# A change to a kernel

A Trainium2 kernel in raw Bass. Each change is traced through the code before it is run; then its result is given, and at the end why.

## The inputs

From the reference program:

~~~python
kernel_name = 'mk_gnn_resnorm_d4_gnn_r32_f0f7fb'
~~~

The reference program's inputs, by name, type and shape:

~~~text
x: float32 [3125, 64]
src: int32 [103125]
dst: int32 [103125]
edge_attr_3: float32 [103125, 3]
edge_attr_32: float32 [103125, 32]
edge_attr_64: float32 [103125, 64]
edge_weight: float32 [103125]
L0_gnn_w_proj: float32 [4, 64, 64]
L0_gnn_radial_score: float32 [4, 64]
L0_gnn_tangential_score: float32 [4, 64]
L0_gnn_radial_distance_scale: float32 []
L0_gnn_w_out: float32 [64, 64]
L1_gnn_w_l: float32 [3, 64, 64]
L1_gnn_b_l: float32 [3, 64]
L1_gnn_w_r: float32 [3, 64, 64]
L1_gnn_gamma: float32 [3, 64]
L1_gnn_beta: float32 [3, 64]
L1_gnn_w_res: float32 [64, 64]
L1_gnn_b_res: float32 [64]
L1_gnn_w_fc: float32 [64, 64]
L1_gnn_b_fc: float32 [64]
L2_gnn_WQ: float32 [64, 64]
L2_gnn_bQ: float32 [64]
L2_gnn_WK: float32 [64, 64]
L2_gnn_bK: float32 [64]
L2_gnn_WV: float32 [64, 64]
L2_gnn_bV: float32 [64]
L2_gnn_WO: float32 [64, 64]
L2_gnn_bO: float32 [64]
L2_gnn_We1: float32 [32, 32]
L2_gnn_be1: float32 [32]
L2_gnn_We2: float32 [32, 8]
L2_gnn_be2: float32 [8]
~~~

## The kernel

This version passes the check below. Parts that the changes do not touch are left out, as marked.

~~~python
import concourse.bass as bass
from concourse import mybir
from contextlib import ExitStack, contextmanager
F32 = mybir.dt.float32
BF16 = mybir.dt.bfloat16
F8 = mybir.dt.float8e4
F16 = mybir.dt.float16
I32 = mybir.dt.int32
ALU = mybir.AluOpType
ACT = mybir.ActivationFunctionType
AX = mybir.AxisListType.X
RMAX = bass.bass_isa.ReduceOp.max
P = 128
N, E, F = 3125, 103125, 64
NW = 25
NP = NW * P
FULLW, RESTW = N // P, N % P
H0, H2, DK = 4, 8, 8
# ... lines 19 to 24 left out
TILES = -(-E // P)
TAIL0 = TILES * P - E
G = 3
TURN = 2 * G
TT = TILES + TURN
CH = -(-TT // P)
HW = 2 * NW
Q, QN = 4, 16
KEY = NW * QN
BATCH = 2048
# ... lines 35 to 40 stand in the diff
HALF = Q * QN
COUNTS = NW * NP // 2
# ... lines 43 to 47 left out
BANK = 512
class Phase:
# ... lines 50 to 54 left out
    def __exit__(self, *a):
        done = self.ctx.__exit__(*a)
# ... lines 57 to 60 left out
    def sb(self, name, shape, dt=F32):
        return self.ctx.enter_context(self.nc.sbuf_tensor(f"{self.name}_{name}", shape, dt))
    def ps(self, name, shape, dt=F32):
        return self.ctx.enter_context(self.nc.psum_tensor(f"{self.name}_{name}", shape, dt))
    def sem(self, name):
        self.sems.append(self.nc.alloc_semaphore(f"{self.name}_{name}"))
        return self.sems[-1]
class Borrowed(Phase):
    def __init__(self, nc, name, flat, start=0):
        super().__init__(nc, name)
        self.flat, self.at = flat, start
    def sb(self, name, shape, dt=F32):
        halves = 1 if dt in (BF16, F16) else 2
        n = halves
        for s in shape[1:]:
            n *= s
        ap = self.flat[0:shape[0], self.at:self.at + n]
        self.at += (n + 31) // 32 * 32
        assert self.at <= NW * NP
        if dt != BF16:
            ap = ap.bitcast(dt)
        if len(shape) == 3:
            ap = ap.rearrange("p (a b) -> p a b", b=shape[2])
        if len(shape) == 4:
            ap = ap.rearrange("p (a b c) -> p a b c", b=shape[2], c=shape[3])
        return ap
class Chain:
    def __init__(self, eng, sem, base=0):
        self.eng, self.sem, self.n, self.base = eng, sem, 0, base
# ... lines 90 to 97 left out
def node_linear(nc, ph, tag, src, weights, fin, fout, bias, dst, scale=None):
# ... lines 99 to 104 left out
        s_staged, s_turned_ps, s_turned, s_out_ps, s_out = (
            ph.sem(n) for n in ("s_staged", "s_turned_ps", "s_turned", "s_out_ps", "s_out"))
# ... lines 107 to 166 left out
def build(nc, a, out):
    with Phase(nc, "all") as whole:
        sb, sem = whole.sb, whole.sem
# ... lines 170 to 172 left out
        table_kv = dram("table_kv", [NP, 2 * F])
# ... lines 174 to 181 left out
        dst_kept = dram("dst_kept", [P, TT])
# ... lines 183 to 187 left out
        flat = arena[:, :]
# ... lines 189 to 191 left out
        spare = Borrowed(nc, "spare", flat, COUNTS)
        parts0 = spare.sb("parts0", [P, NW * 2, 3, TAN], BF16)
        tans = spare.sb("tans", [P, HW + 3, TAN])
        scaled = tans[:, 0:HW, :].rearrange("p (k w) c -> p k w c", k=2)
        this_block = spare.sb("this_block", [P, NW, P // 2], BF16)
        last_block = spare.sb("last_block", [P, NW, P // 2], BF16)
        this_count = this_block[:, :, :].rearrange("p c d -> p (c d)").bitcast(F8).rearrange("p (c d) -> p c d", d=P)
        last_count = last_block[:, :, :].rearrange("p c d -> p (c d)").bitcast(F8).rearrange("p (c d) -> p c d", d=P)
# ... lines 200 to 205 stand in the diff
        most = sb("most", [P, H0 * H2])
        def in_range(v, lo, hi, why):
            return nc.s_assert_within(v, lo, hi, skip_runtime_bounds_check_because=why)
        def least(eng, v, top):
# ... lines 210 to 215 stand in the diff
            return in_range(eng.snap(r), 0, 1, "a comparison")
# ... lines 217 to 222 stand in the diff
            code, why = load_word(eng, 0, col), "packed so by the first stage"
            cum = in_range(eng.snap(code & ((1 << TURN_BIT) - 1)), 0, NW * TILES, why)
            return cum, in_range(eng.snap(code >> TURN_BIT), 1, NW * TILES, why)
        def loop_windows(eng, body, before=None, after=None, again=None):
            with eng.Fori(0, NW) as w:
                code = eng.value_load(visits[0:1, 0, bass.ds(w, 1)], min_val=0, max_val=(1 << 31) - 1)
                why = "packed so by the first stage"
                lo = in_range(eng.snap(code & ((1 << TILE_BIT) - 1)), 0, TILES - 1, why)
                cum = in_range(eng.snap(code >> TILE_BIT), 0, NW * TILES, why)
                end = eng.value_load(visits[0:1, 1, bass.ds(w, 1)], min_val=1, max_val=NW * TILES)
# ... lines 233 to 267 left out
            src_i, dst_f = ph.sb("src_i", [P, TT], I32), ph.sb("dst_f", [P, TT])
# ... lines 269 to 280 left out
            idx = ph.sb(tag + "idx", [P, 1], I32)
            rows = ph.sb(tag + "rows", [P, F])
            rel = ph.sb(tag + "rel", [P, 1])
            into = ph.sb(tag + "into", [P, P])
            width = F if weights is None else A0 * F + A0 + 1
            values = ph.sb(tag + "values", [P, width])
            zeros = ph.sb(tag + "zeros", [P, BANK])
            with Phase(nc, tag) as px:
                acc = px.ps("acc", [P, 2 * BANK])
# ... lines 290 to 350 left out
            into = ph.sb(tag + "into", [P, P])
# ... lines 352 to 359 left out
                def match(dve, w, t, s, n):
                    dve.tensor_scalar(rel[:, :], dst_f[:, bass.ds(t, 1)],
                                      starts[:, bass.ds(w, 1)], None, ALU.subtract).then_inc(s, 1)
                    dve.wait_ge(s, n)
                    dve.tensor_scalar(into[:, :], iota[:, :], rel[:, 0:1], None, ALU.is_equal).then_inc(s, 1)
                    dve.wait_ge(s, n + 1)
# ... lines 366 to 403 left out
        with Phase(nc, "first") as first:
            src_i = first.sb("src_i", [P, TT], I32)
            dst_f = first.sb("dst_f", [P, TT])
            ramp = first.sb("ramp", [P, KEY], F16)
            places = first.sb("places", [P, P], BF16)
            nodes = first.sb("nodes", [P, P])
# ... lines 410 to 415 left out
            with Borrowed(nc, "setup", flat) as ph:
                x_in = ph.sb("x_in", [P, NW, F])
                lens = ph.sb("lens", [P, TT])
                with Borrowed(nc, "strips", flat, ph.at) as pt:
# ... lines 420 to 433 left out
                    sixes_i = pt.sb("sixes_i", [P, MOST_TURNS], I32)
                    sixes = pt.sb("sixes", [P, MOST_TURNS])
                    above = pt.sb("above", [P, NW, MOST_TURNS])
                    win = pt.sb("win", [P, 8, NW])
                    half = pt.sb("half", [P, 4, HW])
                    half_i = pt.sb("half_i", [P, 3, HW], I32)
                    lo_i = pt.sb("lo_i", [P, HW * Q], I32)
# ... lines 441 to 446 stand in the diff
                        pt.sem(n) for n in ("s_zero", "s_ld", "s_pool", "s_ch", "s_floats", "s_turned", "s_reach", "s_all",
                                            "s_copied", "s_kept", "s_tables"))
                    def rows_of(ap):
                        return ap.rearrange("p (c i) -> p c i", i=P)
                    with nc.Block() as block:
# ... lines 452 to 486 left out
                        def _(dve):
# ... lines 488 to 576 left out
                            step(dve.tensor_tensor(win[:, 1, :], win[:, 1, :], win[:, 0, :], ALU.subtract))
                            step(dve.tensor_scalar(win[:, 1, :], win[:, 1, :], 1.0, None, ALU.max))
                            step(dve.memset(win[:, 2, :], 1.0))
                            step(dve.tensor_tensor_scan(win[:, 3, :], win[:, 2, :], win[:, 1, :], 0.0, ALU.mult, ALU.add))
                            step(dve.tensor_tensor(win[:, 4, :], win[:, 3, :], win[:, 1, :], ALU.subtract))
                            step(dve.tensor_copy(win_i[:, 0, :], win[:, 0, :]))
                            step(dve.tensor_copy(win_i[:, 1:3, :], win[:, 3:5, :]))
# ... lines 584 to 589 stand in the diff
                            pe.wait_ge(s_pool, 8)
# ... lines 591 to 594 left out
                            last.then_inc(s_turned, 1)
                        @block.scalar
                        def _(act):
                            act.wait_ge(s_turned, 1)
                            act.copy(src_i[:, :], turn_ps[:, 0, 0:TT]).then_inc(s_copied, 1)
                            act.copy(dst_f[:, :], turn_ps[:, 1, 0:TT]).then_inc(s_copied, 1)
                            act.copy(lens[:, :], turn_ps[:, 2, 0:TT]).then_inc(s_copied, 1)
# ... lines 602 to 607 left out
                top = ph.sb("top", [P, 2, A0 + 1])
                top_all = ph.sb("top_all", [P, 2, A0 + 1])
                spread = ph.sb("spread", [P, A0 + 1])
                rows = ph.sb("rows", [P, NW, ROW0])
                factor_r = ph.sb("factor_r", [P, NW, H0])
                factor_t = ph.sb("factor_t", [P, NW, H0])
                s_ld, s_ch, s_less, s_exp, s_rows = (ph.sem(n) for n in ("s_ld", "s_ch", "s_less", "s_exp", "s_rows"))
# ... lines 615 to 638 left out
                with nc.Block() as block:
# ... lines 640 to 689 left out
                    def _(act):
                        act.wait_ge(s_less, 2)
                        act.activation(factor_r[:, :, :], logits[:, :, 0:H0], ACT.Exp).then_inc(s_exp, 1)
                        act.activation(factor_t[:, :, :], logits[:, :, H0:A0], ACT.Exp).then_inc(s_exp, 1)
                        act.activation(weight[:, :], lens[:, :], ACT.Exp).then_inc(s_exp, 1)
                        act.wait_ge(s_part, 1)
                        act.copy(head_part(0, 0), scaled[:, 0, :, :]).then_inc(s_cast, 1)
            with Phase(nc, "edges0") as ph:
                no_rows = ph.sb("no_rows", [P, P], F16)
                idx = ph.sb("idx", [P, 2 * TURN], I32)
                rows = ph.sb("rows", [P, 2 * TURN, ROW0])
# ... lines 701 to 707 stand in the diff
                most_new = ph.sb("most_new", [P, 4 * H2])
# ... lines 709 to 723 left out
                s_w, s_zero, s_strip, s_idx, s_seen, s_fro, s_into, s_half, s_landed = (
# ... lines 725 to 731 left out
                s_seen_dve, s_most_all = ph.sem("s_seen_dve"), ph.sem("s_most_all")
                s_less, s_parts = ph.sem("s_scaled_less"), ph.sem("s_parts_made")
                s_rows = [ph.sem(f"s_rows{g}") for g in range(4)]
# ... lines 735 to 998 left out
        def norm_group(step, dve, y, out, tmp, st, e, s_var, s_rstd, gamma=None):
# ... lines 1000 to 1012 left out
        ident16 = sb("ident16", [P, P], BF16)
# ... lines 1014 to 1204 left out
                    idx = ph.sb("idx", [P, 1], I32)
# ... lines 1206 to 1211 left out
                        ph.sem(n) for n in ("s_ld", "s_idx", "s_seen", "s_rows", "s_used", "s_ch", "s_neg", "s_zero"))
                    s_exp, s_ch2, s_ch3 = ph.sem("s_exp"), ph.sem("s_ch2"), ph.sem("s_ch3")
# ... lines 1214 to 1371 left out
        def slow_rounds(q3, norms):
            with Borrowed(nc, "slow", flat) as ph:
# ... lines 1374 to 1384 left out
                s_ld, s_ch, s_st = ph.sem("s_ld"), ph.sem("s_ch"), ph.sem("s_st")
# ... lines 1386 to 1457 left out
                s_ch, s_q = ph.sem("s_norms"), ph.sem("s_q")
                with nc.Block() as block:
                    @block.sync
                    def _(sp):
                        with nc.allow_non_contiguous_dma("table rows"):
                            sp.dma_start(by_node(table_kv), kv[:, :, :]).then_inc(s_st, 16)
                            sp.wait_ge(s_q, 1)
# ... lines 1465 to 1467 left out
                    def _(dve):
                        step = Chain(dve, s_ch)
                        dve.tensor_scalar(y[:, :, :], y[:, :, :], float(DK) ** -0.5, None, ALU.mult).then_inc(s_q, 1)
                        dve.wait_ge(s_q, 1)
# ... lines 1472 to 1475 left out
                        step(split_group(step, dve, q3[:, 0:NW, :, :], tmp[:, :, :], y[:, :, :]))
                wipe_counts(ph)
# ... lines 1478 to 1484 stand in the diff
                parts = ph.sb("parts", [P, NW, 3, F], BF16)
# ... lines 1486 to 1500 left out
                top = ph.sb("top", [P, 3 * H2])
# ... lines 1502 to 1505 left out
                half = ph.sb("half", [P, H2])
# ... lines 1507 to 1512 left out
                s_ld, s_x, s_init = ph.sem("s_weights"), ph.sem("s_x_kept"), ph.sem("s_init")
# ... lines 1514 to 1555 left out
                with nc.Block() as block:
                    @block.sync
                    def _(sp):
                        with nc.allow_non_contiguous_dma("rows"):
                            sp.dma_start(by_node(x_kept), x[:, :, :]).then_inc(s_x, 16)
                        for n, name in enumerate("QKVO"):
                            sp.dma_start(w_sq[0:F, n, :], a["L2_gnn_W" + name]).then_inc(s_ld, 16)
# ... lines 1563 to 1569 stand in the diff
                                sp.dma_start(by_node(table_q[g * U * P:(g + 1) * U * P]), kvq[:, g % 2, :, 0:F]).then_inc(s_kv_st[g % 2], 16)
                                sp.dma_start(by_node(table_kv[g * U * P:(g + 1) * U * P]), kvq[:, g % 2, :, F:3 * F]).then_inc(s_kv_st[g % 2], 16)
                        sp.wait_ge(s_kv_st[0], 32 * ((GR + 1) // 2))
                        sp.wait_ge(s_kv_st[1], 32 * (GR // 2))
                        sp.wait_ge(s_x, 48)
# ... lines 1575 to 1689 left out
                    def _(dve):
# ... lines 1691 to 1716 left out
                        def layer_norm(m):
                            r, g = divmod(m, GR)
                            dve.wait_ge(s_lin, m + 1)
                            of = dve.tensor_tensor(y[:, :, :], lin_view(0), each(r), ALU.add)
# ... lines 1721 to 1771 left out
                with nc.If(nc.values_load(flags[0:1, 1:2], min_val=0, max_val=1) > 0):
                    nc.all_engine_barrier()
                    slow_rounds(q3, norms)
                    s_again = ph.sem("s_tables_again")
                    with nc.Block() as block:
# ... lines 1777 to 1783 stand in the diff
                        @block.gpsimd
# ... lines 1785 to 1795 left out
            def attend(tag, clamped):
                with Phase(nc, tag) as ph:
                    src_i, dst_f = edge_src, edge_dst
# ... lines 1799 to 1809 stand in the diff
                    values = ph.sb("values", [P, 2, G, 2 * F + H2])
                    sums = ph.sb("sums", [P, F])
                    t_ps = ph.ps("t_ps", [P, 2, 2 * BANK], BF16)
                    q_ps = ph.ps("q_ps", [P, 2, BANK])
# ... lines 1814 to 1832 stand in the diff
                            pool.iota(nodes[:, :], [[1, P]], base=0, channel_multiplier=0,
# ... lines 1834 to 1904 stand in the diff
                                dve.wait_ge(s_biases[g], 16 * (v + 1))
                                dve.tensor_tensor(nine[:, :, :, DK], bias[:, g], lift[:, :].unsqueeze(1).broadcast_to([P, G, H2]),
                                                  ALU.add).then_inc(s_prod, 1)
                                dve.wait_ge(s_prod, k + 5)
                                dve.tensor_reduce(score[:, h].rearrange("p (j h) -> p j h", h=H2), nine, AX, ALU.add).then_inc(s_score, 1)
# ... lines 1910 to 1952 stand in the diff
                            act.sem_inc(s_sum_st, 16)
                            act.preload_act_table(ACT.Exp)
                            def copy_turned(v, g):
                                act.wait_ge(s_t, 4 * v + g + 3)
                                act.wait_ge(s_q, 4 * v + g + 1)
                                act.copy(into_t[:, g % 2], t_ps[:, g % 2, 0:G * P].rearrange("p (j n) -> p j n", n=P)).then_inc(s_tc, 1)
# ... lines 1959 to 1974 stand in the diff
                                act.wait_ge(s_free, w + 2)
                                act.dma_start(edge_sum[bass.ds(w, 1)].squeeze(0), sums[:, :]).then_inc(s_sum_st, 16)
# ... lines 1977 to 1991 stand in the diff
                                pe.wait_ge(s_tc, k + 1)
                                for j in range(G):
                                    for n in range(3):
                                        last = nc.tensor.matmul(q_ps[:, h, j * F:(j + 1) * F], into_t[:, h, j, :],
                                                                q3[:, bass.ds(w, 1), n, :].squeeze(1), start=(n == 0), stop=(n == 2))
                                last.then_inc(s_q, 1)
                            turn(0, 0)
# ... lines 1999 to 2020 stand in the diff
                with Borrowed(nc, "exact2", flat) as ph:
                    counts_to_dram(ph, True)
                    tables, iotas = edge_tables(ph), node_iota(ph)
                    src_i, dst_f = tables
                    score = ph.sb("score", [P, TT, H2])
                    bias = ph.sb("bias", [P, TT, H2])
                    idx = ph.sb("idx", [P, 2], I32)
# ... lines 2028 to 2031 left out
                    s_st, s_dst, s_idx, s_seen, s_k, s_q, s_used, s_steps, s_ld = (
                        ph.sem(n) for n in ("s_st", "s_dst", "s_idx", "s_seen", "s_k", "s_q", "s_used", "s_steps", "s_ld"))
# ... lines 2034 to 2091 left out
                low = ph.sb("low", [P, 3])
# ... lines 2093 to 2242 left out
                        total = pl.sb("total", [P, NW, F])
# ... lines 2244 to 2285 left out
~~~

## The check

Each version is built for the chip and then run in the instruction-level simulator with its race detector on. The run must end, and the outputs must be finite and agree with the reference within bounds. A version can fail by a data race, a semaphore race, a deadlock, NaN or inf, wrong values, a read of memory that it has not written, or a refusal by the build. The simulator fills memory that was never written with NaN and refuses most reads of bytes that still belong to an earlier tile.

## Change 1, to the kernel above

~~~diff
--- before.py
+++ after.py
@@ -35,6 +35,12 @@
 NB = -(-E // BATCH)
 TURN_BIT, TILE_BIT = 15, 10
 MOST_TURNS = -(-TILES // TURN)
+RUN_BIT, RUN = 15, 4
+FRONT = RUN * G
+GROUPS = -(-TILES // G)
+MOST_VISITS = NW * (GROUPS + RUN)
+THIRD, THIRD_BIT = 683, 11
+assert all(t * THIRD >> THIRD_BIT == t // G for t in range(TILES)) and MOST_VISITS < 1 << RUN_BIT
 assert NW * TILES < 1 << TURN_BIT and TT < 1 << TILE_BIT and NB == HW + 1
 SUM_BANKS = 4
 BANKS_IN_ROUND = (NW + 1) // 2
@@ -200,6 +206,7 @@
         over_by = spare.sb("over_by", [P, HALF * NW], BF16).rearrange("p (c d) -> p c d", d=HALF)
         turns_of = sb("turns_of", [1, 3, HW + 1], I32)
         visits = sb("visits", [1, 2, NW], I32)
+        runs = sb("runs", [1, 3, NW + 2], I32)
         deg = sb("deg", [P, NW])
         flags = sb("flags", [P, 3], I32)
         wide0 = sb("wide0", [P, 1])
@@ -210,6 +217,10 @@
             r = eng.alloc_register()
             eng.reg_alu(r, eng.to_reg(v), top, ALU.min)
             return in_range(eng.snap(r), 0, top, "the smaller of two")
+        def not_below(eng, v, low):
+            r = eng.alloc_register()
+            eng.reg_alu(r, eng.to_reg(v), low if isinstance(low, int) else eng.to_reg(low), ALU.max)
+            return eng.snap(r)
         def is_less(eng, a, b):
             r = eng.alloc_register()
             eng.reg_alu(r, eng.to_reg(a), eng.to_reg(b), ALU.is_lt)
@@ -217,6 +228,10 @@
         def at_once(eng, *values):
             for v in values:
                 eng.to_reg(v)
+        def run_words(eng, word, w, top):
+            code, why = eng.value_load(runs[0:1, word, bass.ds(w, 1)], min_val=0, max_val=(1 << 31) - 1), "packed so by the first stage"
+            low = in_range(eng.snap(code & ((1 << RUN_BIT) - 1)), 0, top[0], why)
+            return low, in_range(eng.snap(code >> RUN_BIT), 0, top[1], why)
         def load_word(eng, word, col):
             return eng.value_load(turns_of[0:1, word, col], min_val=0, max_val=(1 << 31) - 1)
         def turn_range(eng, col):
@@ -441,6 +456,13 @@
                     rlo = pt.sb("rlo", [P, HW + 1])
                     rlo_i = pt.sb("rlo_i", [P, HW + 1], I32)
                     win_i = pt.sb("win_i", [P, 3, NW], I32)
+                    ends_g = pt.sb("ends_g", [P, 2, NW])
+                    ends_i = pt.sb("ends_i", [P, 2, NW], I32)
+                    before_g = pt.sb("before_g", [P, NW])
+                    again_g = pt.sb("again_g", [P, 2, NW])
+                    fresh = pt.sb("fresh", [P, 4, NW])
+                    run_f = pt.sb("run_f", [P, 6, NW + 2])
+                    run_i = pt.sb("run_i", [P, 6, NW + 2], I32)
                     nil = pt.sb("nil", [P, TURN, H2])
                     turn_ps = pt.ps("turn_ps", [P, 3, 2 * BANK])
                     s_zero, s_ld, s_pool, s_ch, s_f, s_turned, s_reach, s_all, s_copied, s_kept, s_tab = (
@@ -584,6 +606,45 @@
                             step(dve.tensor_scalar(win_i[:, 2, :], win_i[:, 2, :], TILE_BIT, None, ALU.logical_shift_left))
                             step(dve.tensor_tensor(visits[0:1, 0, :], win_i[0:1, 2, :], win_i[0:1, 0, :], ALU.bitwise_or))
                             step(dve.tensor_copy(visits[0:1, 1, :], win_i[0:1, 1, :]))
+                            step(dve.tensor_copy(ends_g[:, 0, :], win[:, 0, :]))
+                            step(dve.scalar_tensor_tensor(ends_g[:, 1, :], win[:, 1, :], -1.0, win[:, 0, :], ALU.add, ALU.add))
+                            step(dve.tensor_scalar(ends_g[:, :, :], ends_g[:, :, :], float(THIRD), None, ALU.mult))
+                            step(dve.tensor_copy(ends_i[:, :, :], ends_g[:, :, :]))
+                            step(dve.tensor_scalar(ends_i[:, :, :], ends_i[:, :, :], THIRD_BIT, None, ALU.logical_shift_right))
+                            step(dve.tensor_copy(ends_g[:, :, :], ends_i[:, :, :]))
+                            g_lo, g_hi = ends_g[:, 0, :], ends_g[:, 1, :]
+                            step(dve.tensor_scalar(g_hi, g_hi, float(RUN - 1), None, ALU.max))
+                            step(dve.scalar_tensor_tensor(g_lo, g_hi, float(1 - RUN), g_lo, ALU.add, ALU.min))
+                            step(dve.memset(before_g[:, 0:1], float(-GROUPS)))
+                            step(dve.tensor_copy(before_g[:, 1:NW], ends_g[:, 1, 0:NW - 1]))
+                            step(dve.tensor_tensor(again_g[:, 0, :], g_hi, before_g[:, :], ALU.subtract))
+                            step(dve.tensor_tensor(again_g[:, 1, :], g_lo, before_g[:, :], ALU.is_equal))
+                            reused = again_g[:, 0, :]
+                            step(dve.scalar_tensor_tensor(reused, again_g[:, 0, :], float(RUN), again_g[:, 1, :], ALU.is_ge, ALU.mult))
+                            step(dve.tensor_tensor(g_lo, g_lo, reused, ALU.add))
+                            first_new, new, passes, others = g_lo, fresh[:, 0, :], fresh[:, 1, :], fresh[:, 2, :]
+                            step(dve.scalar_tensor_tensor(new, g_hi, 1.0, first_new, ALU.add, ALU.subtract))
+                            step(dve.scalar_tensor_tensor(passes, new, float(RUN - 1), reused, ALU.add, ALU.add))
+                            step(dve.tensor_copy(ends_i[:, 0, :], passes))
+                            step(dve.tensor_scalar(ends_i[:, 0, :], ends_i[:, 0, :], 2, None, ALU.logical_shift_right))
+                            step(dve.tensor_copy(passes, ends_i[:, 0, :]))
+                            step(dve.scalar_tensor_tensor(others, passes, float(RUN), new, ALU.mult, ALU.subtract))
+                            step(dve.memset(run_f[:, :, :], 0.0))
+                            step(dve.memset(run_f[:, 1, NW:NW + 2], float(FRONT)))
+                            step(dve.memset(run_f[:, 2, NW + 1:NW + 2], float((1 << RUN_BIT) - 1)))
+                            step(dve.memset(fresh[:, 3, :], 1.0))
+                            ones_w = fresh[:, 3, :]
+                            step(dve.tensor_tensor_scan(run_f[:, 3, 0:NW], ones_w, passes, 0.0, ALU.mult, ALU.add))
+                            step(dve.tensor_copy(run_f[:, 0, 1:NW + 1], run_f[:, 3, 0:NW]))
+                            step(dve.tensor_scalar(run_f[:, 1, 0:NW], g_hi, float(G), float(FRONT + G), ALU.mult, ALU.add))
+                            step(dve.scalar_tensor_tensor(run_f[:, 1, 0:NW], passes, float(-FRONT), run_f[:, 1, 0:NW], ALU.mult, ALU.add))
+                            step(dve.tensor_scalar(run_f[:, 4, 0:NW], first_new, float(G), None, ALU.mult))
+                            step(dve.tensor_tensor_scan(run_f[:, 2, 1:NW + 1], ones_w, new, 0.0, ALU.mult, ALU.add))
+                            step(dve.tensor_tensor_scan(run_f[:, 5, 0:NW], ones_w, others, 0.0, ALU.mult, ALU.add))
+                            step(dve.tensor_copy(run_f[:, 5, NW:NW + 1], run_f[:, 5, NW - 1:NW]))
+                            step(dve.tensor_copy(run_i[:, :, :], run_f[:, :, :]))
+                            step(dve.tensor_scalar(run_i[:, 3:6, :], run_i[:, 3:6, :], RUN_BIT, None, ALU.logical_shift_left))
+                            step(dve.tensor_tensor(runs[0:1, :, :], run_i[0:1, 0:3, :], run_i[0:1, 3:6, :], ALU.bitwise_or))
                         @block.tensor
                         def _(pe):
                             pe.wait_ge(s_f, 1)
@@ -701,7 +762,7 @@
                 low = ph.sb("low", [P, 2, Q, P], BF16)
                 cell = ph.sb("cell", [P, 2, Q, KEY], BF16)
                 into_w = ph.sb("into_w", [P, 2, G, P])
-                attr = ph.sb("attr", [P, 4, P])
+                attr = spare.sb("attr", [P, 4, P])
                 attr_t = ph.sb("attr_t", [P, 4, P])
                 hidden = ph.sb("hidden", [P, 4, P])
                 bias_out = ph.sb("bias_out", [P, 4, 4 * H2])
@@ -1478,7 +1539,7 @@
         with Phase(nc, "attention") as layer:
             q3 = layer.sb("q3", [P, NW + 1, 3, F], BF16)
             near = Borrowed(nc, "edge_tables", flat, COUNTS)
-            edge_src, edge_dst = near.sb("src_i", [P, TT], I32), near.sb("dst_f", [P, TT])
+            edge_src, edge_dst = near.sb("src_i", [P, TT], I32), near.sb("dst_f", [P, FRONT + TT])
             w_sq = layer.sb("w_sq", [F + 1, 4, F])
             lift = layer.sb("lift", [P, H2])
             with Phase(nc, "rounds") as ph:
@@ -1563,7 +1624,7 @@
                             sp.dma_start(w_sq[F:F + 1, n, :], a["L2_gnn_b" + name].rearrange("(a f) -> a f", a=1)).then_inc(s_ld, 16)
                         sp.dma_start(b2[:, :], a["L2_gnn_be2"].partition_broadcast(P)).then_inc(s_ld, 16)
                         sp.dma_start(edge_src, src_kept).then_inc(s_x, 16)
-                        sp.dma_start(edge_dst, dst_kept).then_inc(s_x, 16)
+                        sp.dma_start(edge_dst[:, FRONT:FRONT + TT], dst_kept).then_inc(s_x, 16)
                         for g in range(GR):
                             sp.wait_ge(s_kvq, U * g + U)
                             with nc.allow_non_contiguous_dma("table rows"):
@@ -1777,7 +1838,7 @@
                         @block.sync
                         def _(sp):
                             sp.dma_start(edge_src, src_kept).then_inc(s_again, 16)
-                            sp.dma_start(edge_dst, dst_kept).then_inc(s_again, 16)
+                            sp.dma_start(edge_dst[:, FRONT:FRONT + TT], dst_kept).then_inc(s_again, 16)
                             sp.wait_ge(s_again, 32)
                     s_ch2 = ph.sem("s_step2")
                     with nc.Block() as block:
@@ -1799,11 +1860,10 @@
                     zeros = ph.sb("zeros", [P, 2 * F + H2])
                     nodes = ph.sb("nodes", [P, P])
                     starts = ph.sb("starts", [P, NW + 1])
-                    idx = ph.sb("idx", [P, 4 * G], I32)
-                    rows = Borrowed(nc, tag + "_ring", flat, near.at).sb("rows", [P, 4 * G, 2 * F])
+                    idx = ph.sb("idx", [P, RUN * G], I32)
+                    rows = Borrowed(nc, tag + "_ring", flat, near.at).sb("rows", [P, RUN * G, 2 * F])
                     bias = ph.sb("bias", [P, 4, G, H2])
-                    into = ph.sb("into", [P, 2, G, P])
-                    ahead = ph.sb("ahead", [P, 2, G, P], BF16)
+                    into = ph.sb("into", [P, 4, G, P])
                     into_t = ph.sb("into_t", [P, 2, G, P], BF16)
                     prod = ph.sb("prod", [P, 2, G, H2 * (DK + 1)])
                     score = ph.sb("score", [P, 2, G * H2])
@@ -1814,19 +1874,21 @@
                     acc = ph.ps("acc", [P, BANK])
                     s_ld, s_init, s_idx, s_seen, s_ea = (
                         ph.sem(n) for n in ("s_ld", "s_init", "s_idx", "s_seen", "s_ea_go"))
-                    s_into, s_ahead, s_t, s_tc, s_q, s_prod, s_score, s_exp, s_m, s_half, s_free, s_sum_st = (
-                        ph.sem(n) for n in ("s_into", "s_ahead", "s_turned_ps", "s_turned", "s_query", "s_prod", "s_score",
-                                            "s_exp", "s_weighted", "s_half_done", "s_acc_free", "s_sums_stored"))
-                    s_seen_dve = ph.sem("s_seen_dve")
-                    s_rows = [ph.sem(f"s_rows{g}") for g in range(4)]
+                    s_into, s_t, s_tc, s_q, s_prod, s_score, s_exp, s_m, s_half, s_free, s_sum_st = (
+                        ph.sem(n) for n in ("s_into", "s_turned_ps", "s_turned", "s_query", "s_prod", "s_score",
+                                            "s_exp", "s_weighted", "s_visit_done", "s_acc_free", "s_sums_stored"))
+                    s_landed = ph.sem("s_landed")
+                    s_rows = [ph.sem(f"s_rows{g}") for g in range(RUN)]
                     s_eas = [ph.sem(f"s_ea{h}") for h in range(2)]
                     s_biases = [ph.sem(f"s_bias{g}") for g in range(4)]
                     SC = 2 if clamped else 1
+                    halves_of = into[:, :, :, :].rearrange("p a j n -> p (a j n)").bitcast(BF16).rearrange(
+                        "p (a j n t) -> p a j n t", a=4, j=G, t=2)
                     def of_window(eng, w):
-                        hw, why = eng.snap(2 * w), "pairs of turns"
-                        cum, _ = turn_range(eng, bass.ds(hw, 1))
-                        _, end = turn_range(eng, bass.ds(hw + 1, 1))
-                        return (in_range(eng.snap(cum >> 1), 0, NW * TILES, why), in_range(eng.snap(end >> 1), 1, NW * TILES, why), hw)
+                        cum, end = run_words(eng, 0, w, (MOST_VISITS // RUN, MOST_VISITS // RUN))
+                        return cum, in_range(end, 1, MOST_VISITS // RUN, "a window has a pass at least")
+                    def first_columns(eng, w):
+                        return run_words(eng, 1, w, (FRONT + G * (GROUPS - RUN), G * (GROUPS - RUN)))
                     with nc.Block() as block:
                         @block.gpsimd
                         def _(pool):
@@ -1834,71 +1896,89 @@
                                       allow_small_or_imprecise_dtypes=True).then_inc(s_init, 1)
                             pool.iota(starts[:, :], [[P, NW + 1]], base=0, channel_multiplier=0,
                                       allow_small_or_imprecise_dtypes=True).then_inc(s_init, 1)
-                            pairs = in_range(load_word(pool, 0, slice(HW, HW + 1)), 1, NW * TILES, "half of all turns")
-                            with pool.Fori(0, pairs) as i:
-                                for g in range(4):
-                                    pool.wait_ge(s_idx, 4 * i + g + 1)
-                                    pool.wait_ge(s_m, 4 * i + g + 1)
+                            def gather(g):
+                                for j in range(G):
+                                    n = G * g + j
+                                    pool.indirect_dma_start(rows[:, n, :], None, table_kv,
+                                                            bass.IndirectOffsetOnAxis(ap=idx[:, n:n + 1], axis=0)).then_inc(s_rows[g], 16)
+                            def tell_landed(g, times):
+                                pool.wait_ge(s_rows[g], 16 * G * times)
+                                pool.sem_inc(s_landed, 1)
+                            pool.sem_inc(s_landed, 1)
+                            total, _ = run_words(pool, 2, NW, (MOST_VISITS, MOST_VISITS))
+                            turns = in_range(pool.snap((total + 1) >> 2), 1, MOST_VISITS, "four groups in a turn, two before")
+                            at = pool.alloc_register()
+                            pool.reg_mov(at, 0)
+                            pool.wait_ge(s_idx, RUN)
+                            gather(0)
+                            gather(1)
+                            with pool.Fori(0, turns) as i:
+                                w = in_range(pool.snap(at), 0, NW, "windows")
+                                _, again = run_words(pool, 2, w, (MOST_VISITS, MOST_VISITS))
+                                there, again_next = run_words(pool, 2, w + 1, (1 << RUN_BIT, MOST_VISITS))
+                                more = not_below(pool, pool.snap(again_next - again), 0)
+                                at_once(pool, again, there, more)
+                                for n in range(2, 2 + RUN):
+                                    tell_landed((n - 2) % RUN, i + 1)
+                                    passed = is_less(pool, there, 4 * i + n - 2)
+                                    pool.wait_ge(s_half, 4 * i + n + 1 + again + passed * more)
                                     pool.sem_inc(s_seen, 1)
-                                    for j in range(G):
-                                        n = G * g + j
-                                        pool.indirect_dma_start(rows[:, n, :], None, table_kv,
-                                                                bass.IndirectOffsetOnAxis(ap=idx[:, n:n + 1], axis=0)).then_inc(s_rows[g], 16)
+                                    gather(n % RUN)
+                                passed = is_less(pool, there, 4 * i + 4)
+                                pool.reg_alu(at, at, pool.to_reg(passed), ALU.add)
+                            for g in range(2):
+                                tell_landed(g, turns + 1)
                         @block.sync
                         def _(sp):
                             if clamped:
                                 sp.dma_start(src_i, src_kept).then_inc(s_ld, 16)
-                                sp.dma_start(dst_f, dst_kept).then_inc(s_ld, 16)
+                                sp.dma_start(dst_f[:, FRONT:FRONT + TT], dst_kept).then_inc(s_ld, 16)
                             with sp.Fori(0, NW) as w:
-                                cum, end, hw = of_window(sp, w)
-                                rlo = sp.snap(load_word(sp, 2, bass.ds(hw, 1)) >> TILE_BIT)
+                                cum, end = of_window(sp, w)
+                                first, _ = first_columns(sp, w)
                                 with sp.Fori(cum, end) as v:
                                     for g in range(4):
                                         if g % 2 == 0:
-                                            base = least(sp, sp.snap(rlo + 2 * TURN * (v - cum) + g * G), TILES)
-                                        h, tile = g % 2, base + (g % 2) * G
-                                        firsts = [least(sp, sp.snap((tile + j) * P), E - P) for j in range(G)]
+                                            base = in_range(sp.snap(first + FRONT * (v - cum) + g * G), 0, FRONT + G * (GROUPS - RUN + g), "columns")
+                                        h, column = g % 2, base + (g % 2) * G
+                                        firsts = [not_below(sp, least(sp, sp.snap((column + j) * P), E - P + FRONT * P), FRONT * P) - FRONT * P
+                                                  for j in range(G)]
                                         at_once(sp, *firsts)
                                         sp.wait_ge(s_prod, 4 * v + g + 1)
                                         sp.sem_inc(s_ea, 1)
-                                        first_row = in_range(sp.snap(tile * P + BATCH), 0, BATCH + (TT - G) * P, "rows of three tiles")
+                                        first_row = in_range(sp.snap(column * P + (BATCH - FRONT * P)), 0, BATCH + (TT - G) * P,
+                                                             "rows of three tiles")
                                         with nc.allow_non_contiguous_dma("rows"):
                                             sp.dma_start(bias[:, g], bias_kept[bass.ds(first_row, G * P), :].rearrange("(t p) h -> p t h", p=P)
                                                          ).then_inc(s_biases[g], 16)
-                                        sp.wait_ge(s_half, 4 * v + g + 1)
+                                        sp.wait_ge(s_half, 4 * v + g + 3)
                                         sp.sem_inc(s_ea, 1)
                                         for j, e0 in enumerate(firsts):
                                             sp.dma_start(values[:, h, j, F + H2:2 * F + H2],
-                                                         a["edge_attr_64"][bass.ds(e0, P), :]).then_inc(s_eas[h], 16)
+                                                         a["edge_attr_64"][bass.ds(in_range(e0, 0, E - P, "edges"), P), :]).then_inc(s_eas[h], 16)
                         @block.vector
                         def _(dve):
                             dve.memset(zeros[:, :], 0.0).then_inc(s_init, 1)
+                            dve.memset(dst_f[:, 0:FRONT], -1.0)
+                            dve.memset(rows[:, (RUN - 1) * G:RUN * G, :], 0.0).then_inc(s_init, 1)
                             dve.sem_inc(s_m, 4)
                             dve.sem_inc(s_prod, 4)
                             if clamped:
                                 dve.wait_ge(s_ld, 32)
-                            dve.wait_ge(s_init, 3)
-                            def next_idx(base, g):
-                                dve.tensor_copy(idx[:, g * G:(g + 1) * G], src_i[:, bass.ds(base + (g % 2) * G, G)]).then_inc(s_idx, 1)
-                            def match_ahead(w, base, v, g):
-                                h, k = g % 2, 4 * v + g
-                                dve.wait_ge(s_t, k + 1)
-                                for j in range(G):
-                                    last = dve.tensor_scalar(ahead[:, h, j, :], nodes[:, :], starts[:, bass.ds(w, 1)],
-                                                             dst_f[:, bass.ds(base + h * G + j, 1)], ALU.add, ALU.is_equal)
-                                last.then_inc(s_ahead, 1)
-                            def match_into(w, base, v, g):
-                                h, k = g % 2, 4 * v + g
+                            dve.wait_ge(s_init, 4)
+                            def match(w, base, v, g):
+                                k = 4 * v + g
                                 dve.wait_ge(s_half, k + 1)
                                 for j in range(G):
-                                    last = dve.tensor_scalar(into[:, h, j, :], nodes[:, :], starts[:, bass.ds(w, 1)],
-                                                             dst_f[:, bass.ds(base + h * G + j, 1)], ALU.add, ALU.is_equal)
+                                    last = dve.tensor_scalar(into[:, g, j, :], nodes[:, :], starts[:, bass.ds(w, 1)],
+                                                             dst_f[:, bass.ds(base + (g % 2) * G + j, 1)], ALU.add, ALU.is_equal)
                                 last.then_inc(s_into, 1)
-                            def scores(base_next, v, g):
-                                h, k, mine = g % 2, 4 * v + g, rows[:, g * G:(g + 1) * G, 0:F]
+                            def scores(slot, gathered, tile_next, v, g):
+                                h, k = g % 2, 4 * v + g
+                                mine = rows[:, bass.ds(slot, G), 0:F]
                                 nine = prod[:, h].rearrange("p j (h d) -> p j h d", d=DK + 1)
-                                dve.wait_ge(s_rows[g], 16 * G * (v + 1))
-                                next_idx(base_next, g)
+                                dve.wait_ge(s_landed, gathered + 2)
+                                dve.tensor_copy(idx[:, bass.ds(slot, G)], src_i[:, bass.ds(tile_next + g * G, G)]).then_inc(s_idx, 1)
                                 dve.wait_ge(s_q, k + 3)
                                 dve.tensor_tensor(nine[:, :, :, 0:DK], mine.rearrange("p j (h d) -> p j h d", d=DK),
                                                   q_ps[:, h, 0:G * F].rearrange("p (j h d) -> p j h d", d=DK, h=H2), ALU.mult)
@@ -1910,43 +1990,43 @@
                                 if clamped:
                                     dve.wait_ge(s_score, SC * k + 1)
                                     dve.tensor_scalar(score[:, h], score[:, h], 0.0, None, ALU.min).then_inc(s_score, 1)
-                            def weigh(v, g):
-                                h, mine = g % 2, rows[:, g * G:(g + 1) * G, F:2 * F]
+                            def weigh(slot, v, g):
+                                h, mine = g % 2, rows[:, bass.ds(slot, G), F:2 * F]
                                 dve.wait_ge(s_exp, 4 * v + g + 1)
                                 dve.tensor_tensor(values[:, h, :, 0:F].rearrange("p j (h d) -> p j h d", d=DK),
                                                   mine.rearrange("p j (h d) -> p j h d", d=DK),
                                                   values[:, h, :, F:F + H2].unsqueeze(3).broadcast_to([P, G, H2, DK]),
                                                   ALU.mult).then_inc(s_m, 1)
-                            start_lo = in_range(dve.snap(load_word(dve, 2, slice(0, 1)) >> TILE_BIT), 0, TILES, "first tile")
-                            start_on = least(dve, dve.snap(start_lo + TURN), TILES)
-                            for g in range(4):
-                                next_idx(start_on if g > 1 else start_lo, g)
+                            first_on, tile_on = first_columns(dve, 0)
+                            for g in range(RUN):
+                                dve.tensor_copy(idx[:, g * G:(g + 1) * G], src_i[:, bass.ds(tile_on + g * G, G)]).then_inc(s_idx, 1)
                             for g in range(2):
-                                match_ahead(0, start_lo, 0, g)
-                            match_into(0, start_lo, 0, 0)
+                                match(0, first_on, 0, g)
                             with dve.Fori(0, NW) as w:
-                                cum, end, hw = of_window(dve, w)
-                                rlo = dve.snap(load_word(dve, 2, bass.ds(hw, 1)) >> TILE_BIT)
-                                rlo_next = dve.snap(load_word(dve, 2, bass.ds(hw + 2, 1)) >> TILE_BIT)
+                                cum, end = of_window(dve, w)
+                                first, _ = first_columns(dve, w)
+                                first_next, tile_new = first_columns(dve, w + 1)
+                                fetched, again = run_words(dve, 2, w, (MOST_VISITS, MOST_VISITS))
+                                kept_one = dve.snap(fetched - 1)
+                                ahead_of = dve.snap(4 * cum - again)
+                                at_once(dve, kept_one, ahead_of)
                                 with dve.Fori(cum, end) as v:
-                                    done = dve.snap(rlo + 2 * TURN * (v - cum))
-                                    bases = [least(dve, done, TILES), least(dve, dve.snap(done + TURN), TILES)]
+                                    done = dve.snap(v - cum)
+                                    base = in_range(dve.snap(first + FRONT * done), 0, FRONT + G * (GROUPS - RUN), "columns")
                                     going = is_less(dve, v + 1, end)
                                     w_next = in_range(dve.snap(w + 1 - going), 0, NW, "one past the last at most")
-                                    on = in_range(dve.snap(rlo_next + going * (done + 2 * TURN - rlo_next)), 0, 1 << 16, "tiles")
-                                    nexts = [least(dve, on, TILES), least(dve, dve.snap(on + TURN), TILES)]
-                                    at_once(dve, *bases, w_next, *nexts)
+                                    base_next = in_range(dve.snap(first_next + going * (base + FRONT - first_next)), 0, FRONT + G * (GROUPS - RUN), "columns")
+                                    tile_next = in_range(dve.snap(tile_new + going * (base - tile_new)), 0, G * (GROUPS - RUN), "tiles")
+                                    at_once(dve, base, w_next, base_next, tile_next)
                                     for g in range(4):
+                                        gathered = not_below(dve, dve.snap(ahead_of + 4 * done + g), kept_one)
+                                        slot = in_range(dve.snap((gathered & (RUN - 1)) * G), 0, (RUN - 1) * G, "four slots")
+                                        scores(slot, gathered, tile_next, v, g)
                                         if g < 2:
-                                            match_ahead(w, bases[1], v, g + 2)
+                                            match(w, base + 2 * G, v, g + 2)
                                         else:
-                                            match_ahead(w_next, nexts[0], v + 1, g - 2)
-                                        scores(nexts[g // 2], v, g)
-                                        if g < 3:
-                                            match_into(w, bases[(g + 1) // 2], v, g + 1)
-                                        else:
-                                            match_into(w_next, nexts[0], v + 1, 0)
-                                        weigh(v, g)
+                                            match(w_next, base_next, v + 1, g - 2)
+                                        weigh(slot, v, g)
                         @block.scalar
                         def _(act):
                             act.sem_inc(s_free, 1)
@@ -1959,16 +2039,16 @@
                             copy_turned(0, 0)
                             copy_turned(0, 1)
                             with act.Fori(0, NW) as w:
-                                cum, end, hw = of_window(act, w)
+                                cum, end = of_window(act, w)
                                 with act.Fori(cum, end) as v:
                                     for g in range(4):
                                         k = 4 * v + g
-                                        copy_turned(v + (g + 2) // 4, (g + 2) % 4)
                                         act.wait_ge(s_score, SC * k + SC)
-                                        act.wait_ge(s_half, k + 1)
+                                        act.wait_ge(s_half, k + 3)
                                         act.activation(values[:, g % 2, :, F:F + H2], score[:, g % 2].rearrange("p (j h) -> p j h", h=H2),
                                                        ACT.Exp).then_inc(s_exp, 1)
-                                act.wait_ge(s_half, 4 * end + 2)
+                                        copy_turned(v + (g + 2) // 4, (g + 2) % 4)
+                                act.wait_ge(s_half, 4 * end + 4)
                                 act.copy(attn[:, bass.ds(w, 1), :].squeeze(1), acc[:, 0:F + H2])
                                 act.wait_ge(s_sum_st, 16 * w + 16)
                                 act.copy(sums[:, :], acc[:, F + H2:2 * F + H2]).then_inc(s_free, 1)
@@ -1977,15 +2057,14 @@
                             act.wait_ge(s_sum_st, 16 * NW + 16)
                         @block.tensor
                         def _(pe):
-                            pe.sem_inc(s_half, 2)
+                            pe.sem_inc(s_half, 4)
                             pe.sem_inc(s_t, 2)
                             pe.sem_inc(s_q, 2)
-                            pe.wait_ge(s_init, 3)
+                            pe.wait_ge(s_init, 4)
                             def turn(v, g):
-                                h, k = g % 2, 4 * v + g
-                                pe.wait_ge(s_ahead, k + 1)
+                                pe.wait_ge(s_into, 4 * v + g + 1)
                                 for j in range(G):
-                                    last = nc.tensor.transpose(t_ps[:, h, j * P:(j + 1) * P], ahead[:, h, j, :], ident16[:, :])
+                                    last = nc.tensor.transpose(t_ps[:, g % 2, j * P:(j + 1) * P], halves_of[:, g, j, :, 1], ident16[:, :])
                                 last.then_inc(s_t, 1)
                             def query(w, v, g):
                                 h, k = g % 2, 4 * v + g
@@ -1999,22 +2078,20 @@
                             turn(0, 1)
                             query(0, 0, 0)
                             with pe.Fori(0, NW) as w:
-                                cum, end, hw = of_window(pe, w)
+                                cum, end = of_window(pe, w)
                                 pe.wait_ge(s_free, w + 1)
                                 nc.tensor.matmul(acc[:, 0:2 * F + H2], zeros[:, 0:P], zeros[:, :], start=True, stop=True)
                                 with pe.Fori(cum, end) as v:
                                     w_next = in_range(pe.snap(w + 1 - is_less(pe, v + 1, end)), 0, NW, "one past the last at most")
                                     at_once(pe, w_next)
                                     for g in range(4):
-                                        pe.wait_ge(s_tc, 4 * v + g + 1)
+                                        query(w if g < 3 else w_next, v + (g + 1) // 4, (g + 1) % 4)
                                         turn(v + (g + 2) // 4, (g + 2) % 4)
-                                        query(w if g < 3 else w_next, v + (g + 1) // 4, (g + 1) % 4)
                                         h, k = g % 2, 4 * v + g
-                                        pe.wait_ge(s_into, k + 1)
                                         pe.wait_ge(s_eas[h], 16 * G * (2 * v + g // 2 + 1))
                                         pe.wait_ge(s_m, k + 5)
                                         for j in range(G):
-                                            last = nc.tensor.matmul(acc[:, 0:2 * F + H2], into[:, h, j, :], values[:, h, j, :],
+                                            last = nc.tensor.matmul(acc[:, 0:2 * F + H2], into[:, g, j, :], values[:, h, j, :],
                                                                     start=False, stop=True, skip_group_check=True)
                                         last.then_inc(s_half, 1)
             def exact_shift():
~~~

### Trace

1. Inventory, in diff order.
   - Constants: `RUN` 4, `FRONT` 12, `GROUPS`, `MOST_VISITS`, `THIRD`.
   - New `runs` [1,3,27] I32; helpers `not_below` and `run_words`.
   - New strip tiles `ends_g` to `run_i`, and about 39 DVE steps that fill `runs`.
   - `attr` moves from `ph` to `spare`.
   - `edge_dst` gains 12 front columns; both loads and the clamped load shift to `FRONT:`.
   - `attend`: `into` goes to four slots, `ahead` goes, `s_ahead` and `s_seen_dve` go, `s_landed` comes.
   - Pool gathers only new groups; sp, DVE, act and PE get new wait counts and a new order.

2. Constants. TILES = ceil(103125/128) = 806, so GROUPS = 269 and MOST_VISITS = 25*273 = 6825, below 32768. 805*683 = 549815 is exact in fp32. The largest packed words have both fields below 2^15, so they fit 30 bits.

3. Filling `runs`. `g_hi = max(.., 3)` and `g_lo = min(g_lo, g_hi-3)`, so an unreused window has at least 4 groups. `reused` needs `g_hi - before >= 4` and `g_lo == before`, so `new` is again at least 4. `passes` = (new+3+reused)>>2, `others` = 4*passes - new, hence 0 to 4. Word 0 packs passes before and through w; word 1 the first column and first new tile; word 2 groups fetched before w and others through w. `run_f` is zeroed before the partial writes, and `run_f[5]` column 25 copies column 24. Every step waits through `step`, and the later blocks read `runs` after this block. No byte is read unwritten.

4. Index ranges. `first = 12 + 3*(g_hi+1) - 12*passes`. Window 0 with 9 groups has 3 passes: 12+27-36 = 3. The upper end is 12+807-12 = 807, equal to the declared bound 12+3*265. A visit reaches column 807+11 = 818, and `dst_f` has 12+812 = 824. `src_i` reaches 795+11 = 806, inside 812. Edge addresses are clamped to 0..E-P by `least` and `not_below`. All stay in bounds.

5. Bias rows below `BATCH`: could a front column read unwritten DRAM? Column 3 gives row 384+2048-1536 = 896. That is inside the tensor. Who writes rows 0..2047 lies in lines left out, so this stays an unproved risk. In window 0 it arises only when its group count is not a multiple of four.

6. Slot correctness. A visit uses `gathered = max(4*cum - again + q, fetched - 1)`. With window 0 having 11 groups, others = 1: q=0 gives -1, slot `(-1 & 3)*3` = 9, wait `s_landed >= 1`. Pool's first `sem_inc` gives that 1, and `memset(rows[:, 9:12])` fills the slot. q=1 gives gathered 0 and wait 2. At a window's last pass `tile_next` is the next window's first new tile, so gathered there+g gets group first_new+g. With others = 4 all four early visits write `idx` of the kept slot; the last writes visit 7, gathered there+3, the proper occupant. The right index wins.

7. Can pool gather over a slot still in use, or with a stale `idx`? Group m replaces m-4, whose visit is m-4+again. Completion shows as `s_half` = 4+(m-4+again)+1 = m+1+again, the printed wait. If m-4 is the window's last, `there` = m-3 < m-2, so `passed` adds the next window's others, covering its repeat visits. Since every window has at least 4 new groups, a turn crosses at most one boundary and `at` advances once. DVE's `idx` copy precedes `weigh`, then `s_m`, PE and `s_half`, so the index is ordered before the gather. For m=3 in the first turn, `s_half` may already be 4, but `wait_ge(s_idx, RUN)` follows DVE's `wait_ge(s_init, 4)`; the slot-3 memset is therefore earlier. The removed per-gather `s_idx` wait is covered.

8. Last trip. turns = (T+1)>>2 and gathers = 2+4*turns, between T and T+3. The largest m is T+2, waiting for T+3+again, while `s_half` ends at 4+T+again. After the last window `there` is 32767 and the zero in column 26 is turned into `more` = 0 by `not_below`. `s_rows[0]` and `[1]` each receive turns+1 gathers, and the final tells wait for exactly that. Nothing hangs here. Each `s_rows[g]` has one gather set outstanding, since m is told before m+4 is issued.

9. Cross-engine cycle. DVE visit u: scores(u), match(u+2), weigh(u). PE visit u: query(u+1), turn(u+2), matmul(u). Act visit u: exp(u), copy_turned(u+2). scores(u) needs query(u), in PE visit u-1; that needs the copy in act visit u-2, which needs turn(u) in PE visit u-2, which needs match(u) in DVE visit u-2. match(u+2) waits `s_half >= u+3`, matmul u-2. Of these edges all point backward or down the listed order but one: weigh(u) needs exp(u) of the same visit, and exp(u) needs only scores(u), which comes before weigh(u), and work of earlier visits. At a window end act waits 4*end+4 only after its copies, and PE waits `s_free` after its turns, so no cycle appears.

10. Buffer reuse. `into` slot g was last read by matmul u-2, closed by u+3. The removed PE wait on `s_tc` is supplied inside query(u+1), which waits for u+2 copies, covering t_ps of visit u before turn(u+2). query(u+1) overwrites the q_ps half of u-1 after matmul(u-1), which waited for weigh(u-1), behind scores(u-1). `values[h]` is closed by `s_half >= k+3` in act and sp. t_ps and q_ps halves are one 2 KiB bank each, so writer and reader are in different banks.

11. `halves_of[..., 1]` takes the upper half of an fp32 1.0, 0x3F80, which is bf16 1.0; zeros stay zero. The SBUF start is 2-byte aligned, which the Trainium skill on SBUF operand alignment permits for bf16.

12. `memset(dst_f[:, 0:FRONT], -1.0)` carries no increment. The next DVE memset increments `s_init` and DVE waits for 4, with ScalarE/VectorE queues strict FIFO per the Trainium skill on PSUM. The first read of those columns comes after that wait.

13. Space and registers. `attend` grows by 3072-1536 = 1536 bytes; `runs` by 324; `attr` leaves 2048 bytes in edges0 for 1024 halves of `spare`. TAN is in left-out lines, so the `Borrowed` assertion cannot be summed. sp now makes twelve `least` and twelve `not_below` registers per pass; the register limit and release rule do not show. Signed max of -1 is also needed in window 0, and the Trainium skill does not say how the register ALU treats it.

14. Weighing. No printed line yields a certain fault. The riskiest new access is the gather into a kept slot, closed by `pool.wait_ge(s_half, 4 * i + n + 1 + again + passed * more)`. Residual risks are the early bias rows, register pressure and signed max. The forecast is a pass.

Verdict before the run: it passes the check (chance of passing: 72 in 100).

### Result

The version passed the check. It also gave the right result on a Trainium2 chip.

## Why change 1 passed

A near version failed with a semaphore race:

~~~text
SemaphoreRace: Pool (I-9916) increments semaphore 116:edges2_s_landed from 2 to 3 and is not ordered after DVE (I-15267)'s wait for it >= 2, which can be met by Activation (I-10886) (incremented it to 1) and also by this update: on hardware the wait may pass after either.
~~~

From that version to this one:

~~~diff
--- before.py
+++ after.py
@@ -1905,4 +1905,5 @@
                                 pool.wait_ge(s_rows[g], 16 * G * times)
                                 pool.sem_inc(s_landed, 1)
+                            pool.sem_inc(s_landed, 1)
                             total, _ = run_words(pool, 2, NW, (MOST_VISITS, MOST_VISITS))
                             turns = in_range(pool.snap((total + 1) >> 2), 1, MOST_VISITS, "four groups in a turn, two before")
@@ -1916,5 +1917,5 @@
                                 _, again = run_words(pool, 2, w, (MOST_VISITS, MOST_VISITS))
                                 there, again_next = run_words(pool, 2, w + 1, (1 << RUN_BIT, MOST_VISITS))
-                                more = pool.snap(again_next - again)
+                                more = not_below(pool, pool.snap(again_next - again), 0)
                                 at_once(pool, again, there, more)
                                 for n in range(2, 2 + RUN):
@@ -2031,5 +2032,4 @@
                             act.sem_inc(s_free, 1)
                             act.sem_inc(s_sum_st, 16)
-                            act.sem_inc(s_landed, 1)
                             act.preload_act_table(ACT.Exp)
                             def copy_turned(v, g):
~~~

Pool announces landed gathers on `s_landed`. DVE waits `gathered + 2`, one more than the number of groups needed, so that window 0 can wait for 1 when `gathered` is -1. Some engine must supply that extra 1, and this is the place most easily broken.

The near version let Activation supply it, through `act.sem_inc(s_landed, 1)`, while Pool's `pool.sem_inc(s_landed, 1)` in `tell_landed` supplied the rest. Nothing orders Activation's increment before Pool's first tell. DVE's wait for 2 can then be met by Activation's 1 and Pool's first tell, or by Pool's first two tells if Activation is late. That is the message: Pool's update from 2 to 3 is not ordered after DVE's wait for >= 2, which Activation (I-10886) helped to meet.

Here the extra increment stands in Pool's own stream, before any tell. Only Pool increments `s_landed`, so each threshold has one increment that meets it. The `more` line differs too, but it increments nothing: the difference is negative only at `w` = `NW`, where `there` is 32767 and `passed` is 0, so no wait changes. The rule behind the message: an increment that a wait did not count, but that could meet the wait in place of one that it counted, must be ordered after the wait or after the increments that the wait counted.

By the code, Activation adds at most 1, so the near version's wait for `gathered + 2` still implied `gathered + 1` landed groups. Harm on a chip is therefore not shown; no chip run of that version is given.

The trace in hindsight. The forecast was right. Steps 6 to 8 decided it: they trace slot choice, the gather's reuse wait and the final tells. Step 6 uses "Pool's first `sem_inc` gives that 1" but never asks which engines increment `s_landed`, the point on which the near version failed.

Step 1 is false: "about 39 DVE steps" is 35.

Step 5 (writers of the first bias rows) and step 13 (space, registers, signed max) rested on left-out lines or unknown behaviour. The result shows no fault from them for these inputs, in the simulator and on the chip.

To carry over. When a change adds a semaphore with an initial credit, check that the credit and the later increments come from one engine's ordered stream, or that each increment a wait does not count is ordered after that wait or after the increments it counted.
